# A change to a kernel

A Trainium2 kernel in raw Bass. Each change is traced through the code before it is run; then its result is given, and at the end why.

## The inputs

From the reference program:

~~~python
kernel_name = 'mk_flamingo_gated_d2_seqx_r8_74f243'
~~~

The reference program's inputs, by name, type and shape:

~~~text
x: float32 [32, 128, 128]
ctx_1024: float32 [32, 128, 128]
g_xattn: float32 [2]
g_ffn: float32 [2]
L0_xattn_Wq: float32 [128, 128]
L0_xattn_bq: float32 [128]
L0_xattn_Wk: float32 [128, 128]
L0_xattn_bk: float32 [128]
L0_xattn_Wv: float32 [128, 128]
L0_xattn_bv: float32 [128]
L0_xattn_Wo: float32 [128, 128]
L0_xattn_bo: float32 [128]
L0_ffn_wg1: float32 [128, 32]
L0_ffn_bg1: float32 [32]
L0_ffn_wg2: float32 [32, 40]
L0_ffn_bg2: float32 [40]
L0_ffn_We: float32 [20, 128, 128]
L0_ffn_be: float32 [20, 128]
L1_xattn_Wq: float32 [128, 128]
L1_xattn_bq: float32 [128]
L1_xattn_Wk: float32 [128, 128]
L1_xattn_bk: float32 [128]
L1_xattn_Wv: float32 [128, 128]
L1_xattn_bv: float32 [128]
L1_xattn_Wo: float32 [128, 128]
L1_xattn_bo: float32 [128]
L1_ffn_k0: bool [256, 512]
L1_ffn_k1: bool [512, 512]
L1_ffn_k2: bool [512, 128]
L1_ffn_s0: float32 []
L1_ffn_s1: float32 []
L1_ffn_s2: float32 []
~~~

## The kernel

This version passes the check below. Parts that the changes do not touch are left out, as marked.

~~~python
# ... lines 1 to 4 stand in the diff
F32 = mybir.dt.float32
F16 = mybir.dt.float16
BF16 = mybir.dt.bfloat16
U8 = mybir.dt.uint8
I32 = mybir.dt.int32
ALU = mybir.AluOpType
ACT = mybir.ActivationFunctionType
AX = mybir.AxisListType
SEQS, T, D = 32, 128, 128
GB = 4
GROUPS = SEQS // GB
W = GB * T
H, HD = 16, 8
QUADS, PLACES = 4, 4
# ... lines 19 to 26 left out
NEG = -1e30
EXTRA = 1
NE = 4
NE4 = 8
BUFS = 3
# ... lines 32 to 37 stand in the diff
        self.eng, self.sem, self.n, self.reg, self.stride = eng, sem, 0, None, 0
    def __call__(self, ins):
        self.later(ins)
# ... lines 41 to 44 left out
    def settle(self):
        self.eng.wait_ge(self.sem, self.n if self.reg is None else self.reg * self.stride + self.n)
# ... lines 47 to 51 left out
def build(nc, a, out):
    ctx = ExitStack()
    with ctx:
        def sb(name, shape, dt=F32):
            return ctx.enter_context(nc.sbuf_tensor(name, shape, dt))
# ... lines 57 to 60 left out
        X = sb("X", [T, SEQS + GB * EXTRA, D])
# ... lines 62 to 73 left out
        QS = [sb(f"QS{u}", [D, 4, W], F16) for u in range(2)]
        KS = [sb(f"KS{u}", [D, 4, W], F16) for u in range(2)]
        Qst = [sb(f"Qst{u}", [128, QUADS, W], F16) for u in range(BUFS)]
        Kst = [sb(f"Kst{u}", [128, QUADS, W], F16) for u in range(BUFS)]
        Vpad = [sb(f"Vpad{u}", [T, GB, VH, 32]) for u in range(BUFS)]
        Eq = [sb(f"Eq{k}", [T, QUADS, T]) for k in range(6)]
# ... lines 80 to 91 left out
        GT3 = sb("GT3", [128, GROUPS * W], BF16)
        xs = [Eq[k][:, :, :].rearrange("d i t -> d (i t)") for k in range(4)]
        xs_hi, xs_lo = ([tile[:, part, :] for tile in QS + KS] for part in range(2))
        We_hi = [Qst[0][:, k, :] for k in range(E // SPAN)]
        We_lo = [tile[:, 2, :] for tile in QS + KS]
        yT = sb("yT", [D, W])
        scratch = [XN2T[:, k * W:(k + 1) * W] for k in range(6)]
        zmin, zexp, zmax = ({"q": scratch[2 * k], "k": scratch[2 * k + 1]} for k in range(3))
        den = sb("den", [128, W])
        dens = [den[:, :], On[:, 1, :]]
        E4 = [tile[:, :, :] for tile in Eq] + [Oraw[:, k, :].rearrange("s (i t) -> s i t", i=PLACES) for k in range(2)]
        phiQ = [sb(f"phiQ{u}", [128, W]) for u in range(2)]
# ... lines 104 to 110 stand in the diff
        We = sb("We", [D, E, D])
        beR = sb("beR", [128, D])
        beres = sb("beres", [128, D])
        BE = sb("BE", [128, PARTS, D], BF16)
        bkcut = sb("bkcut", [128, D], BF16)
        BK = sb("BK", [128, D], BF16); ONES = sb("ONES", [128, T], BF16)
        k0 = sb("k0", [D, 2, FF], U8); k1 = sb("k1", [128, FC, FF], U8); k2 = sb("k2", [128, FC, D], U8)
        w0 = sb("w0", [D, FF], F16); w1 = sb("w1", [128, FC, FF], F16); w2 = sb("w2", [128, FC, D], F16)
# ... lines 119 to 125 stand in the diff
        xh, xl = Qst[0][:, 0, :], Qst[0][:, 1, :]
        u0h, u0l, u1h, u1l = (tile[:, :, :] for tile in Kst + Qst[1:2])
        M0, M1, PA0, PA1, PB0, PB1, PO0, PO1 = (bank(n) for n in ("M0", "M1", "PA0", "PA1", "PB0", "PB1", "PO0", "PO1"))
        PA, PB, PO = [PA0, PA1], [PB0, PB1], [PO0, PO1]
# ... lines 130 to 143 stand in the diff
            S[name] = sem(name)
        STACKED = [[sem(f"stacked{u}_quad{q}") for q in range(QUADS)] for u in range(BUFS)]
        PER_QUAD = 16 * 2
        STACKED4 = (GROUPS + 1) // BUFS * PER_QUAD
# ... lines 148 to 150 left out
        LN3 = LN2 + GROUPS
        LN4 = LN3 + GROUPS + EXTRA
        def known(n, least):
            return isinstance(n, int) and n < least
# ... lines 155 to 157 left out
        def uses(n):
            return n // BUFS + 1
# ... lines 160 to 168 left out
        def _(sp):
            xg = a["x"].rearrange("b t d -> t b d")
            sp.dma_start(X[:, 0:2 * GB, :], xg[:, 0:2 * GB, :]).then_inc(S["x_first"], 16)
            sp.dma_start(ctxg[0][:, :], a["ctxT"][:, 0:W]).then_inc(S["ctx0_in0"], 16)
            sp.dma_start(ctxg[1][:, :], a["ctxT"][:, W:2 * W]).then_inc(S["ctx0_in1"], 16)
# ... lines 174 to 179 left out
            sp.dma_start(X[:, 2 * GB:SEQS, :], xg[:, 2 * GB:SEQS, :]).then_inc(S["x_rest"], 16)
            def stack(dst, src, u, q):
                sp.dma_start(dst[u][:, q, :], src[32 * q:32 * q + 32, :, :]).then_inc(STACKED[u][q], 16)
            for n in range(-1, GROUPS + 1):
# ... lines 184 to 201 left out
                if n >= 0 and n + 2 < GROUPS:
                    sp.wait_ge(S["v_ps"], n + 1)
                    sp.dma_start(ctxg[n % 2][:, :], group(a["ctxT"], n + 2, W)).then_inc(S[f"ctx0_in{n % 2}"], 16)
# ... lines 205 to 207 left out
            sp.dma_start(ctxg[0][:, :], a["ctxT"][:, 0:W]).then_inc(S["ctx1_in0"], 16)
            sp.dma_start(ctxg[1][:, :], a["ctxT"][:, W:2 * W]).then_inc(S["ctx1_in1"], 16)
            def next_ctx(n, u):
                sp.wait_ge(S["k3_ps"], n)
                sp.dma_start(ctxg[1 - u][:, :], group(a["ctxT"], n + 1, W)).then_inc(S[f"ctx1_in{1 - u}"], 16)
            def linear_group(n, g, u):
# ... lines 214 to 223 left out
                sp.wait_ge(S["q3_hi"], n + 1)
                sp.wait_ge(S["q3_lo"], n + 1)
# ... lines 226 to 230 left out
            with sp.Fori(0, GROUPS) as n:
                sp.wait_ge(S["out_ready"], n + 1)
                sp.dma_start(og[:, bass.ds(n * GB, GB), :], X[:, bass.ds(n * GB, GB), :]).then_inc(S["out_done"], 16)
            sp.wait_ge(S["out_done"], 16 * GROUPS)
        @block.scalar
        def _(act):
            for dst, src in ((Wq0, "WqT0"), (Wk0, "WkT0"), (Wv0, "WvT0")):
                act.dma_start(dst[:, :], a[src]).then_inc(S["w_attn"], 16)
            for j, src in enumerate(("bq0", "bk0", "bv0")):
                act.dma_start(cols[:, j:j + 1], column(src)).then_inc(S["w_attn"], 16)
# ... lines 241 to 255 stand in the diff
                    act.wait_ge(S["q_ps"], n)
                nc.scalar.copy(xnT[:, :], M0[:, :]).then_inc(S["xnT_ready"], 1)
            def gate_input(n):
                act.wait_ge(S["t2_ps"], n + 1)
                nc.scalar.copy(group(XN2T, n, W), M0[:, :]).then_inc(S["t2_ready"], 1)
            def gate_gelu(n):
# ... lines 262 to 266 left out
                nc.scalar.activation(hT[0:HID, :], M0[0:HID, :], ACT.Gelu, bias=bg1[:, :]).then_inc(S["hid_ready"], 1)
            def gate_exp(n):
                act.wait_ge(S["lmax"], n + 1)
                nc.scalar.activation(PRB[:, :, :].rearrange("t s e -> t (s e)"), LOG[:, :, :].rearrange("t s e -> t (s e)"),
                                     ACT.Exp).then_inc(S["lexp"], 1)
            def weights_scaled(k):
# ... lines 273 to 275 left out
                nc.scalar.activation(span, span, ACT.Copy, scale=SCALE1).then_inc(S["we_scaled"], 1)
            def weights_high(k):
                act.wait_ge(S["we_scaled"], k + 1)
                if k == 0:
                    act.wait_ge(S["pb_ps"], (GROUPS - 1) * 16)
                nc.scalar.copy(We_hi[k].rearrange("d (e n) -> d e n", e=SPLIT), We[:, SPAN * k:SPAN * k + SPLIT, :])\
                  .then_inc(S["we_high"], 1)
            def gates_by_expert(n):
                act.wait_ge(S["gt_ps"], n + 1)
                nc.scalar.copy(group(GT3, n, W), M0[:, :]).then_inc(S["gt_ready"], 1)
            def queries_high(n):
                act.wait_ge(S["q_ps"], n + 1)
                if known(n, 1):
                    act.wait_ge(S["prep_q"], 1)
                else:
                    parts_read((n - 1) % BUFS, uses(n - 1) * PER_QUAD)
                nc.scalar.activation(QS[0][:, 0:3:2, :], M1[:, :].unsqueeze(1).broadcast_to([128, 2, W]),
                                     ACT.Identity, bias=cols[:, 5:6]).then_inc(S["q_hi"], 1)
            def keys_high(n):
                act.wait_ge(S["k_ps"], n + 1)
                nc.scalar.activation(KS[0][:, 0:2, :], M0[:, :].unsqueeze(1).broadcast_to([128, 2, W]),
                                     ACT.Identity, bias=cols[:, 1:2]).then_inc(S["k_hi"], 1)
            def values_by_token(n):
# ... lines 299 to 305 left out
                for i in range(PLACES):
                    at = 32 * i + HD * (i % 3)
# ... lines 308 to 327 left out
            def exponentials(n, pair):
                for c in (2 * pair, 2 * pair + 1):
                    done = n * 16 + c
# ... lines 331 to 385 left out
            def inputs_high(g, e):
                if e % SPAN < SPLIT:
# ... lines 388 to 390 left out
                    nc.scalar.copy(xs_hi[e % SPAN], xs[e % 4]).then_inc(S["xs_high"], 1)
            def mix_group(g, gates, inputs):
# ... lines 393 to 414 left out
                nc.scalar.activation(yT[:, :], PO0[:, :], ACT.Copy, scale=1 / (SCALE1 * SCALE1)).then_inc(S["y3_T"], 1)
# ... lines 416 to 424 left out
            def linear_group(n, g, u):
                def queries_sides():
                    act.wait_ge(S["q3_ps"], n + 1)
                    if n == 0:
                        act.wait_ge(S["prep_rest"], 2)
# ... lines 430 to 456 stand in the diff
                    act.wait_ge(S["k3_phi"], n + 1)
                    if known(n, 2):
# ... lines 459 to 462 left out
                    for i in range(PLACES):
                        at = 40 * i
                        last = nc.scalar.copy(
                            vout[:, :, 0:4 * D].rearrange("t b (q e) -> t b q e", e=D)[:, :, :, at:at + HD],
                            phiK[:, :, :].rearrange("t b (q e) -> t b q e", e=32)[:, :, :, 8 * i:8 * i + HD])
                    last.then_inc(S["k3_ready"], 1)
                def values_high():
                    act.wait_ge(S["v3_ps"], n + 1)
                    parts_read(u, stacked4(n - 2))
                    nc.scalar.activation(KS[u][:, 0:2, :], M0[:, :].unsqueeze(1).broadcast_to([128, 2, W]),
                                         ACT.Identity, bias=cols[:, 4:5]).then_inc(S["v3_hi"], 1)
                for p in range(8):
                    if g is not None:
                        c = 2 * p + 1
                        act.wait_ge(S["p4b_odd"], g * 8 + (p + 1))
                        if not (known(g, 1) and c < NE4):
# ... lines 479 to 505 stand in the diff
                nc.scalar.copy(xh[:, :], M0[:, :]).then_inc(S["x4_hi"], 1)
            def relu_hi(dst, ready, done, n, chunks=range(FC)):
                for f in chunks:
                    act.wait_ge(S[ready], n * FC + (f + 1))
                    nc.scalar.activation(dst[:, f, :], RING[f][:, :], ACT.Relu).then_inc(S[done], 1)
            def mlp_group(n, more):
# ... lines 512 to 515 left out
                if more:
                    ln_norm(n + 2, n + (LN4 + 2), "t4_ps", n + 2)
            x_hi(0)
            ln_norm(1, LN4 + 1, "t4_ps", 1)
# ... lines 520 to 523 left out
            relu_hi(u1h, "l2_ps", "u1_hi", GROUPS - 1)
        @block.gpsimd
        def _(pool):
# ... lines 527 to 540 stand in the diff
                return g_.affine_select(out=e, in_=e, compare_op=ALU.is_ge, fill=0.0, base=0,
                                        pattern=[[0, PLACES], [1, T]], channel_multiplier=-1)
            def power(i):
                pool.wait_ge(S["ln_var"], i + 1)
                if not known(i, 1):
                    pool.wait_ge(S["normed"], i)
                g_.tensor_tensor(rstd[:, :], veps[:, :], halfneg[:, :], ALU.pow).then_inc(S["ln_pow"], 1)
                pool.wait_ge(S["ln_pow"], i * 2 + 1)
                g_.tensor_tensor(moved[:, :], mv[:, :, 0], rstd[:, :], ALU.mult).then_inc(S["ln_pow"], 1)
                pool.wait_ge(S["ln_pow"], i * 2 + 2)
                g_.tensor_tensor(shift[:, :], zeroT[:, :], moved[:, :], ALU.subtract).then_inc(S["ln_rstd"], 1)
            pool.wait_ge(S["eps_const"], 1)
# ... lines 553 to 556 left out
            last.then_inc(S["kq_const"], 1)
# ... lines 558 to 563 left out
            ones.then_inc(S["vpad_clear"], 1)
            def xb_add(bias, g, used, ready):
                if not known(g, 1):
                    pool.wait_ge(S[used], g)
                g_.tensor_tensor(XB[:, :, :], group(X, g), bias[:, :].unsqueeze(1).broadcast_to([T, GB, D]), ALU.add)\
                  .then_inc(S[ready], 1)
            def mixture_constants():
# ... lines 571 to 573 left out
                g_.tensor_tensor(expert_rows[:, :], expert_rows[:, :], idf[:, 64:64 + E], ALU.add).then_inc(S["expert_rows"], 1)
                step(g_.iota(iotaI[:, :], [[-1, E]], base=E, channel_multiplier=0))
                g_.tensor_copy(rank[:, :], iotaI[:, :]).then_inc(S["moe_consts"], 1)
            def weights_low(k):
                if k == 0:
                    for q in range(QUADS):
                        pool.wait_ge(STACKED[(GROUPS - 1) % BUFS][q], uses(GROUPS - 1) * PER_QUAD)
                pool.wait_ge(S["we_high"], k + 1)
                g_.tensor_tensor(We_lo[k].rearrange("d (e n) -> d e n", e=SPLIT), We[:, SPAN * k:SPAN * k + SPLIT, :],
                                 We_hi[k].rearrange("d (e n) -> d e n", e=SPLIT), ALU.subtract).then_inc(S["we_split"], 1)
# ... lines 584 to 607 left out
            for s in range(SLOTS):
                n, p = divmod(s, 8)
                if s >= 8 + LEAD:
                    g, pair = divmod(s - 8 - LEAD, 8)
                    for c in (2 * pair, 2 * pair + 1):
                        pool.wait_ge(S["e_exp"], g * 16 + c + 1)
                        g_.affine_select(out=Eq[c % NE][:, :, :], in_=Eq[c % NE][:, :, :], compare_op=ALU.is_ge, fill=0.0,
                                         base=0, pattern=[[0, QUADS], [1, T]], channel_multiplier=-1)\
# ... lines 616 to 620 left out
                if p == 7 and 2 <= n:
                    if n == 2:
                        pool.wait_ge(S["prep_bo"], 1)
# ... lines 624 to 627 left out
            def mix_group(g, layer_norm=None, at=0):
                for e in range(E):
                    if layer_norm is not None and e == at:
                        power(layer_norm)
                    if e % SPAN < SPLIT:
                        pool.wait_ge(S["xs_high"], g * SPLITS + splits(e))
                        g_.tensor_tensor(xs_lo[e % SPAN], xs[e % 4], xs_hi[e % SPAN], ALU.subtract).then_inc(S["xs_low"], 1)
# ... lines 635 to 638 left out
            mix_group(GROUPS - 1, LN3, 6)
            def linear_group(n, g, u):
                def phi_q():
                    pool.wait_ge(S["q3_exp"], n + 1)
                    pool.wait_ge(S["q3_max"], n + 1)
                    if not known(n, 2):
                        pool.wait_ge(S["p4_den"], n - 1)
# ... lines 646 to 653 stand in the diff
                    if not known(n, 1):
                        pool.wait_ge(S["k3_ready"], n)
                        pool.wait_ge(S["z3_ps"], n)
                    g_.tensor_tensor(phiK[:, :, :].rearrange("t b d -> t (b d)"), zmax["k"], zexp["k"], ALU.add)\
                      .then_inc(S["k3_phi"], 1)
                for p in range(8):
# ... lines 660 to 674 stand in the diff
            attention_schedule(linear_group)
            xb_add(bo1, GROUPS - 1, "x3_ready", "p4_xb")
            with pool.Fori(LN4 + 1, LN4 + GROUPS) as n:
                power(n)
        @block.vector
        def _(dve):
            v = nc.vector
            step = Steps(dve, S["dve_step"])
            def ln_stats(i, at):
                src = group(X, i)
                if not known(at, 1):
                    dve.wait_ge(S["ln_rstd"], at)
                for b in range(GB):
                    last = v.bn_stats(stats[:, b, :], src[:, b, :])
                step(last)
                v.memset(veps[:, :], EPS)
                for b in range(GB):
                    last = v.bn_aggr(mv[:, b, :], stats[:, b, :])
                step(last)
# ... lines 694 to 699 stand in the diff
            s = float(1.0 / np.sqrt(np.float32(HD)))
            v.tensor_scalar_mul(Wq0[:, :], Wq0[:, :], s)
            v.tensor_scalar_mul(cols[:, 5:6], cols[:, 0:1], s).then_inc(S["prep_q"], 1)
            v.tensor_copy(bvrep[:, :], cols[:, 2:3].broadcast_to([D, T])).then_inc(S["bv_rep"], 1)
            def prepare_output():
                v.memset(X[:, SEQS:SEQS + GB, :], 0.0)
                v.memset(beR[:, :], 0.0)
                dve.wait_ge(S["tanh_done"], 1)
                dve.wait_ge(S["w_wo"], W_WO)
                dve.wait_ge(S["bo_ps"], 1)
                v.tensor_scalar_mul(Wo0[:, :], Wo0[:, :], tg[:, 0:1]).then_inc(S["prep_wo"], 1)
                step(v.tensor_tensor(bo0[:, :], bo0[:, :], PO1[:, 0:D], ALU.add))
# ... lines 712 to 718 stand in the diff
                step(v.tensor_scalar_mul(fac[:, 1:2], sg[:, 1:2], 0.25))
                step(v.tensor_tensor(w0[:, :], k0[:, 0, :], k0[:, 1, :], ALU.subtract))
                v.tensor_scalar_mul(w0[:, :], w0[:, :], sg[:, 2:3])
                v.tensor_scalar(w1[:, :, :], k1[:, :, :], fac[:, 1:2], fac[:, 2:3], ALU.mult, ALU.subtract)
                v.tensor_scalar(w2[:, :, :], k2[:, :, :], 2.0, -1.0, ALU.mult, ALU.add)
                step(v.tensor_tensor(sc[:, 0:2], sc[:, 0:2], sg[:, 0:2], ALU.mult))
                step(v.tensor_tensor(fac[:, 0:1], sc[:, 0:1], sc[:, 1:2], ALU.mult))
                step(v.tensor_tensor(fac[:, 0:1], fac[:, 0:1], sc[:, 2:3], ALU.mult))
                step(v.tensor_scalar(fac[:, 0:1], fac[:, 0:1], tg[:, 3:4], 32.0, ALU.mult, ALU.mult))
                step(v.tensor_scalar_mul(beR[:, :], beR[:, :], SCALE1))
                step(v.tensor_copy(BE[:, 0, :], beR[:, :]))
                step(v.tensor_tensor(beres[:, :], beR[:, :], BE[:, 0, :], ALU.subtract))
                step(v.tensor_copy(BE[:, 1, :], beres[:, :]))
# ... lines 732 to 738 stand in the diff
                v.tensor_copy(BK[0:1, :], bkcut[0:1, :])
                step(v.tensor_tensor(bk1[:, :], bk1[:, :], bkcut[:, :], ALU.subtract))
                step(v.tensor_copy(bkcut[:, :], bk1[:, :]))
                v.tensor_copy(BK[32:33, :], bkcut[32:33, :])
                step(v.tensor_tensor(bk1[:, :], bk1[:, :], bkcut[:, :], ALU.subtract))
                v.tensor_copy(BK[64:65, :], bk1[64:65, :]).then_inc(S["prep_rest"], 1)
            def by_token(g):
# ... lines 746 to 748 left out
                heads = lambda ps: ps[:, :].rearrange("t (b q r) -> t b q r", b=GB, q=QUADS)
                first, second = heads(M0), heads(M1)
# ... lines 751 to 755 left out
                v.tensor_tensor(Otok[:, :, :, 3, :], second[:, :, :, 0:HD],
                                rden[:, :, :, 3].unsqueeze(3).broadcast_to([T, GB, QUADS, HD]), ALU.mult).then_inc(S["o_tok"], 1)
# ... lines 758 to 765 left out
            def maxima(n, pair):
# ... lines 767 to 769 left out
                for j in range(2):
                    i = 2 * (pair % 2) + j
                    dve.wait_ge(S["pa_ps"], n * 16 + 2 * pair + j + 1)
                    v.reduce_max(rowmax[:, b, i, :], PA[j][:, :].rearrange("t (q s) -> t q s", q=QUADS), AX.X)\
                     .then_inc(S["pa_free"], 1)
            def maxima_split(n):
                dve.wait_ge(S["pa_free"], 16 * (n + 1))
# ... lines 777 to 911 left out
            def x_lo(n):
                dve.wait_ge(S["x4_hi"], n + 1)
                v.tensor_tensor(xl[:, :], M0[:, :], xh[:, :], ALU.subtract).then_inc(S["x4_lo"], 1)
            def add_y4(g):
                dve.wait_ge(S["p4_xb"], g + 1)
                dve.wait_ge(S["p4_y"], g + 1)
                v.tensor_tensor(group(X, g).rearrange("t b d -> t (b d)"), XB[:, :, :].rearrange("t b d -> t (b d)"),
                                M1[:, :], ALU.add).then_inc(S["x3_ready"], 1)
            def denominators(g, u):
                dve.wait_ge(S["z3_ps"], g + 1)
                v.tensor_tensor(dens[u], phiQ[u][:, :], M0[:, :], ALU.mult).then_inc(S["p4_den"], 1)
            def invert(g, u, lo, hi):
                dve.wait_ge(S["p4_eps"], g + 1)
                step.later(v.reciprocal(dens[u][:, lo * T:hi * T], dens[u][:, lo * T:hi * T]))
            def normalise4(g, u):
# ... lines 927 to 930 left out
                v.tensor_tensor(On[:, 0, :], dens[u], PO[u][:, :], ALU.mult).then_inc(S["p4_o"], 1)
            def linear_group(n, g, u):
                before = g is not None and not known(g, 1)
                def weigh(p):
# ... lines 935 to 938 left out
                    v.tensor_tensor(E4[c % NE4], RING[c % 4][:, :].rearrange("s (i t) -> s i t", i=PLACES),
                                    triT[:, :].unsqueeze(1).broadcast_to([T, PLACES, T]), ALU.mult)\
                     .then_inc(S["p4_aD"], 1)
                def values_low():
# ... lines 943 to 962 stand in the diff
                            ln_stats(0, LN4)
                        if p == 5:
                            ln_stats(1, LN4 + 1)
                        if p >= 6:
                            invert(g, 1 - u, 2 * p - 12, 2 * p - 10)
# ... lines 968 to 970 left out
            def relu_lo(dst, hi, hi_done, done, n, chunks=range(FC)):
                for f in chunks:
                    dve.wait_ge(S[hi_done], n * FC + (f + 1))
                    v.scalar_tensor_tensor(dst[:, f, :], RING[f][:, :], 0.0, hi[:, f, :], ALU.max, ALU.subtract)\
                     .then_inc(S[done], 1)
            relu_lo(u0l, u0h, "u0_hi", "u0_lo", 0)
            add_y4(GROUPS - 1)
            def mlp_out(n):
                dve.wait_ge(S["l3_ps"], n + 1)
                x = group(X, n).rearrange("t b d -> t (b d)")
                v.scalar_tensor_tensor(x, M1[:, :], fac[:, 0:1], x, ALU.mult, ALU.add).then_inc(S["out_ready"], 1)
# ... lines 982 to 997 left out
        def _(pe):
            mm = nc.tensor.matmul
            def transposes(dst, src, done):
                for b in range(GB):
                    last = nc.tensor.transpose(dst[:, b * T:(b + 1) * T], src[:, b, :], idf[:, :])
                last.then_inc(S[done], 1)
            def cols_of(b):
                return slice(b * T, (b + 1) * T)
            pe.wait_ge(S["pool_consts"], 1)
# ... lines 1007 to 1010 left out
            def place_scores(u, p):
                b, first = p // 2, 2 * (p % 2)
                for q in range(QUADS):
                    for j, done in enumerate(("p4b_even", "p4b_odd")):
                        rows = slice(32 * (first + j), 32 * (first + j) + 32)
# ... lines 1016 to 1024 left out
            def gate_transposes(n):
                pe.wait_ge(S["normed"], n + (LN2 + 1))
# ... lines 1027 to 1035 left out
            def gate_hidden(n):
# ... lines 1037 to 1042 left out
                mm(M0[0:HID, :], wg1[:, :], group(XN2T, n, W), start=True, stop=True).then_inc(S["hid_ps"], 1)
            def gate_logits(n):
# ... lines 1045 to 1052 left out
                for b in range(GB):
                    last = mm((M1 if known(n, 1) else PO1)[:, b * E:(b + 1) * E], hT[:, cols_of(b)], wg2[:, :], start=True, stop=True)
                last.then_inc(S["log_ps"], 1)
            def transpose_gates(n):
# ... lines 1057 to 1062 left out
                    pe.wait_ge(S["hid_ready"], n + 2)
                for b in range(GB):
                    last = mm(M0[:, cols_of(b)], G3[:, b, :], idb[:, :], start=True, stop=True)
# ... lines 1066 to 1102 stand in the diff
                    pe.wait_ge(S["v_ready"], n + 1)
                    if known(n, 1):
                        pe.wait_ge(S["prep_bo"], 1)
# ... lines 1106 to 1116 stand in the diff
                if known(n, 1):
                    pe.wait_ge(S["prep_q"], 1)
                elif known(n, 4):
# ... lines 1120 to 1122 left out
                mm(M1[:, :], Wq0[:, :], xnT[:, :], start=True, stop=True).then_inc(S["q_ps"], 1)
            def keys(n):
# ... lines 1125 to 1128 left out
                mm(M0[:, :], Wk0[:, :], ctxg[n % 2][:, :], start=True, stop=True).then_inc(S["k_ps"], 1)
# ... lines 1130 to 1136 left out
            def next_normalised(n):
                pe.wait_ge(S["normed"], n + 1)
# ... lines 1139 to 1178 left out
            def project_out(n):
                pe.wait_ge(S["o_norm"], n + 1)
                if known(n, 1):
                    pe.wait_ge(S["prep_wo"], 1)
# ... lines 1183 to 1185 left out
            pe.wait_ge(S["normed"], 1)
# ... lines 1187 to 1191 left out
            pe.wait_ge(S["bv_rep"], 1)
            mm(PO1[:, 0:D], bvrep[:, :], Wo0[:, :], start=True, stop=True).then_inc(S["bo_ps"], 1)
            for s in range(SLOTS + 1):
# ... lines 1195 to 1216 left out
                    out_by_token(n - 2)
                if p == 7 and 2 <= n:
# ... lines 1219 to 1227 stand in the diff
                if e == 0:
                    pe.wait_ge(S["gt_ready"], g + 1)
                if not (known(g, 1) and e < 4):
                    pe.wait_ge(S["xs_ready"], g * E + (e - 3))
                mm(RING[e % 4][:, :], SELE[:, e, :], group(GT3, g, W), start=True, stop=True).then_inc(S["bc_ps"], 1)
            def mix_group(g, more, inputs):
# ... lines 1234 to 1239 left out
                for e in range(E):
# ... lines 1241 to 1250 left out
                    if not more and e == 14:
                        pe.wait_ge(S["normed"], LN3 + 1)
                        transposes(M0, xn, "t3_ps")
                    k, j = divmod(e, SPAN)
                    if j < SPLIT:
# ... lines 1256 to 1262 left out
                        mm(PO0[:, :], We_hi[k][:, own], xs_lo[j], start=False, stop=False).then_inc(S["xs_used"], 1)
                    else:
                        pe.wait_ge(S["xs_ready"], g * E + (e + 1))
                        mm(PO0[:, :], We[:, e, :], xs[e % 4], start=False, stop=e == E - 1).then_inc(S["xs_used"], 1)
# ... lines 1267 to 1280 left out
            pe.wait_ge(S["pa_free"], GROUPS * 16)
# ... lines 1282 to 1292 left out
            def linear_group(n, g, u):
                ug = 1 - u
                def queries_values():
                    pe.wait_ge(S["t3_ready"], n + 1)
                    if known(n, 1):
                        pe.wait_ge(S["x2_ready"], GROUPS)
# ... lines 1299 to 1304 stand in the diff
                def keys():
                    pe.wait_ge(S["q3_max"], n + 1)
                    pe.wait_ge(S["q3_min"], n + 1)
                    mm(M1[:, :], ONES[:, :], BK[:, :].unsqueeze(1).broadcast_to([128, GB, D]), start=True, stop=False)
                    for b in range(GB):
                        last = mm(M1[:, cols_of(b)], ctxg[u][:, cols_of(b)], Wk1[:, :], start=False, stop=b == GB - 1)
                    last.then_inc(S["k3_ps"], 1)
# ... lines 1312 to 1317 left out
                def next_transposed():
                    pe.wait_ge(S["normed"], n + (LN3 + 1))
                    pe.wait_ge(S["p4_den"], n)
                    transposes(M0, xn, "t3_ps")
                def scores(p):
                    if p == 0:
                        for q in range(QUADS):
                            pe.wait_ge(STACKED[ug][q], stacked4(g))
# ... lines 1326 to 1329 left out
                def weigh_keys(g, ug, pair):
                    for m in (2 * pair, 2 * pair + 1):
                        b, i = m // 4, m % 4
                        pe.wait_ge(S["p4_aP" if m % 2 else "p4_aD"], g * 8 + (pair + 1))
# ... lines 1334 to 1346 left out
                for p in range(8):
# ... lines 1348 to 1352 left out
                    if p == 0 and n is not None:
                        next_transposed()
                    if p == 1 and n is not None:
# ... lines 1356 to 1364 stand in the diff
                        pe.wait_ge(S["p4_den"], GROUPS)
                        transposes(M0, xn, "t4_ps")
                if n is None:
                    for p in range(8 - PAIRS_BEHIND, 8):
                        weigh_keys(g, ug, p)
            def linear_out(g, keys_read):
                pe.wait_ge(S["p4_o"], g + 1)
                pe.wait_ge(S["k3_min"], keys_read)
# ... lines 1373 to 1379 left out
            def mlp_first(n):
                pe.wait_ge(S["x4_lo"], n + 1)
                for f in range(FC):
# ... lines 1383 to 1386 left out
                    mm(RING[f][:, :], w0[:, cols_f], xl[:, :], start=False, stop=True).then_inc(S["l1_ps"], 1)
# ... lines 1388 to 1395 left out
            def mlp_third(n):
                pe.wait_ge(S["u1_lo"], n * FC + FC)
                if known(n, 1):
                    pe.wait_ge(S["x3_ready"], GROUPS)
# ... lines 1400 to 1447 left out
~~~

## The check

Each version is built for the chip and then run in the instruction-level simulator with its race detector on. The run must end, and the outputs must be finite and agree with the reference within bounds. A version can fail by a data race, a semaphore race, a deadlock, NaN or inf, wrong values, a read of memory that it has not written, or a refusal by the build. The simulator fills memory that was never written with NaN and refuses most reads of bytes that still belong to an earlier tile.

## Change 1, to the kernel above

~~~diff
--- before.py
+++ after.py
@@ -1,4 +1,5 @@
 from contextlib import ExitStack
+import math
 import numpy as np
 import concourse.bass as bass
 from concourse import mybir
@@ -32,6 +33,7 @@
 LEAD = 4
 SLOTS = 8 * GROUPS + LEAD + 8
 VH = 16
+ROWS = 32
 SCALE1 = 32.0
 class Steps:
     def __init__(self, eng, sem):
@@ -104,7 +106,7 @@
         phiK = sb("phiK", [T, GB, D])
         Wq0 = sb("Wq0", [D, D]); Wk0 = sb("Wk0", [D, D]); Wv0 = sb("Wv0", [D, D]); Wo0 = sb("Wo0", [D, D])
         Wq1 = sb("Wq1", [D, D]); Wk1 = sb("Wk1", [D, D]); Wv1 = sb("Wv1", [D, D]); Wo1 = sb("Wo1", [D, D])
-        cols = sb("cols", [128, 8])
+        cols = sb("cols", [128, 10])
         bvrep = sb("bvrep", [D, T])
         bo0 = sb("bo0", [T, D]); bo1 = sb("bo1", [T, D]); bk1 = sb("bk1", [T, D])
         wg1 = sb("wg1", [D, HID]); bg1 = sb("bg1", [HID, 1]); wg2 = sb("wg2", [HID + 1, E])
@@ -119,7 +121,9 @@
         gates = sb("gates", [128, 4]); tg = sb("tg", [128, 4])
         sc = sb("sc", [128, 3]); sg = sb("sg", [128, 3]); fac = sb("fac", [128, 3])
         idf = sb("idf", [128, 128]); idb = sb("idb", [128, 128], BF16); idh = sb("idh", [128, 128], F16)
-        maskA = sb("maskA", [T, T], BF16)
+        later_keys = sb("later_keys", [T, ROWS], BF16); later_rows = sb("later_rows", [T, PLACES * (T + ROWS)], BF16)
+        unit = sb("unit", [T, ROWS]); place = sb("place", [T, 1])
+        rampI = sb("rampI", [T, ROWS], I32); ramp = sb("ramp", [T, 2, ROWS])
         triT = sb("triT", [T, T])
         SELE = sb("SELE", [128, E, 128], BF16); expert_rows = sb("expert_rows", [128, E])
         iotaI = sb("iotaI", [T, E], I32); rank = sb("rank", [T, E])
@@ -130,14 +134,14 @@
         RING = [PB0, PB1, PA0, PA1]
         S = {}
         for name in ("x_first x_rest w_attn w_rest w_wo gates_in "
-                     "pool_consts expert_rows vpad_clear kq_const eps_const prep_q prep_wo prep_bo tanh_done bv_rep bo_ps "
+                     "pool_consts mask_consts expert_rows vpad_clear kq_const eps_const prep_q prep_wo prep_bo tanh_done bv_rep bo_ps "
                      "ctx0_in0 ctx0_in1 ctx1_in0 ctx1_in1 ln_var ln_pow ln_rstd normed dve_step pool_step "
                      "xnT_ps xnT_ready q_ps q_hi q_lo k_ps k_hi k_lo v_ps v_ready "
                      "pa_ps pa_free m_split m_ps m_T m_in0 m_in1 m_in2 "
                      "pb_ps e_exp e_masked pv_done o_raw ot_ps o_tok on_ps o_norm y_ps x1_ready xb_ready "
                      "t2_ps t2_ready hid_ps hid_ready log_ps lmax lexp gates_done moe_consts "
                      "gt_ps gt_ready bc_ps xs_ready xs_high xs_low xs_used we_scaled we_high we_split y3_T y3_tps x2_ready prep_rest "
-                     "t3_ps t3_ready q3_ps q3_min q3_exp q3_max q3_phi q3_hi q3_wide q3_lo "
+                     "t3_ps t3_ready q3_ps q3_min q3_exp q3_max q3_phi q3_hi q3_lo "
                      "v3_ps v3_hi v3_lo k3_ps k3_min k3_exp k3_max k3_phi k3_ready z3_ps vclear "
                      "p4b_even p4b_odd p4_aD p4_cp p4_aP p4_pv p4_den p4_eps p4_o p4_y x3_ready p4_xb "
                      "t4_ps x4_hi x4_lo l1_ps u0_hi u0_lo l2_ps u1_hi u1_lo l3_ps out_ready out_done").split():
@@ -241,15 +245,16 @@
             def parts_read(u, count):
                 for q in range(QUADS):
                     act.wait_ge(STACKED[u][q], count)
-            def ln_norm(i, at, read, reads):
+            def ln_norm(i, at, read, reads, lo=0, hi=GB):
                 act.wait_ge(S["ln_rstd"], at + 1)
                 if reads is not None:
                     act.wait_ge(S[read], reads)
                 src = group(X, i)
-                for b in range(GB):
+                for b in range(lo, hi):
                     last = nc.scalar.activation(xn[:, b, :], src[:, b, :], ACT.Identity, bias=shift[:, b:b + 1],
                                                 scale=rstd[:, b:b + 1])
-                last.then_inc(S["normed"], 1)
+                if hi == GB:
+                    last.then_inc(S["normed"], 1)
             def normalised_t(n, count):
                 act.wait_ge(S["xnT_ps"], count)
                 if not known(n, 1):
@@ -430,27 +435,24 @@
                     else:
                         act.wait_ge(S["q3_phi"], n)
                     nc.scalar.activation(zmin["q"], M1[:, :], ACT.Relu, bias=cols[:, 6:7], scale=-1.0).then_inc(S["q3_min"], 1)
-                    nc.scalar.activation(zmax["q"], M1[:, :], ACT.Relu, bias=cols[:, 3:4]).then_inc(S["q3_max"], 1)
+                    nc.scalar.activation(zmax["q"], M1[:, :], ACT.Relu, bias=cols[:, 8:9], scale=SCALE1)\
+                      .then_inc(S["q3_max"], 1)
                 def queries_exp():
                     act.wait_ge(S["q3_min"], n + 1)
-                    if n:
-                        act.wait_ge(S["q3_lo"], n)
-                    nc.scalar.activation(zexp["q"], zmin["q"], ACT.Exp, scale=-1.0).then_inc(S["q3_exp"], 1)
+                    nc.scalar.activation(zexp["q"], zmin["q"], ACT.Exp, bias=cols[:, 9:10], scale=-1.0).then_inc(S["q3_exp"], 1)
                 def q_hi():
                     act.wait_ge(S["q3_phi"], n + 1)
-                    nc.scalar.activation(QS[u][:, 0:3:2, :], phiQ[u][:, :].unsqueeze(1).broadcast_to([128, 2, W]), ACT.Copy,
-                                         scale=SCALE1).then_inc(S["q3_hi"], 1)
-                    nc.scalar.activation(zexp["q"], phiQ[u][:, :], ACT.Copy, scale=SCALE1).then_inc(S["q3_wide"], 1)
-                def keys_sides():
-                    act.wait_ge(S["k3_ps"], n + 1)
+                    nc.scalar.copy(QS[u][:, 0:3:2, :], phiQ[u][:, :].unsqueeze(1).broadcast_to([128, 2, W]))\
+                      .then_inc(S["q3_hi"], 1)
+                def keys_max():
+                    act.wait_ge(S["k3_min"], n + 1)
                     if n:
                         act.wait_ge(S["k3_phi"], n)
-                    nc.scalar.activation(zmin["k"], M1[:, :], ACT.Relu, scale=-1.0).then_inc(S["k3_min"], 1)
                     nc.scalar.activation(zmax["k"], M1[:, :], ACT.Relu).then_inc(S["k3_max"], 1)
                 def keys_exp():
                     act.wait_ge(S["k3_min"], n + 1)
-                    nc.scalar.activation(zexp["k"], zmin["k"], ACT.Exp, scale=-1.0).then_inc(S["k3_exp"], 1)
-                def denominators_eps():
+                    nc.scalar.activation(zexp["k"], zmin["k"], ACT.Exp).then_inc(S["k3_exp"], 1)
+                def denominators_eps(n, u):
                     act.wait_ge(S["p4_den"], n + 1)
                     nc.scalar.activation(dens[u], dens[u], ACT.Identity, bias=cols[:, 7:8]).then_inc(S["p4_eps"], 1)
                 def place_keys():
@@ -479,27 +481,29 @@
                             act.wait_ge(S["p4_pv"], g * 16 + (c + 1 - NE4))
                         nc.scalar.copy(E4[c % NE4].rearrange("s i t -> s (i t)"), RING[c % 4][:, :])\
                           .then_inc(S["p4_cp"], 1)
+                    if p == 0 and g is not None:
+                        denominators_eps(g, 1 - u)
                     if n is None:
                         if p == 4:
                             ln_norm(0, LN4, None, None)
                         continue
-                    if p == 0 and not known(n, 1):
+                    if p == 0 and n:
                         linear_t(n, n + 1)
                     if p == 1:
                         queries_sides()
+                    if p == 2:
                         values_high()
-                    if p == 2:
                         queries_exp()
                     if p == 3:
+                        ln_norm(n + 1, n + (LN3 + 1), "t3_ps", n + 1, 0, 2)
+                    if p == 4:
+                        keys_max()
+                        keys_exp()
                         q_hi()
-                        keys_sides()
-                    if p == 4:
-                        keys_exp()
+                    if p == 5:
+                        ln_norm(n + 1, n + (LN3 + 1), "t3_ps", n + 1, 2, GB)
                     if p == 6:
                         place_keys()
-                    if p == 7:
-                        denominators_eps()
-                        ln_norm(n + 1, n + (LN3 + 1), "t3_ps", n + 1)
             attention_schedule(linear_group)
             def x_hi(n):
                 act.wait_ge(S["t4_ps"], n + 1)
@@ -527,14 +531,12 @@
             g_ = nc.gpsimd
             step = Steps(pool, S["pool_step"])
             g_.memset(idf[:, :], 0.0)
-            g_.memset(maskA[:, :], 0.0)
             step(g_.memset(triT[:, :], 1.0))
             step(g_.affine_select(out=idf[:, :], in_=idf[:, :], compare_op=ALU.not_equal, fill=1.0, base=0,
                                   pattern=[[-1, 128]], channel_multiplier=1))
-            g_.affine_select(out=maskA[:, :], in_=maskA[:, :], compare_op=ALU.is_ge, fill=NEG, base=0,
-                             pattern=[[-1, T]], channel_multiplier=1)
             g_.affine_select(out=triT[:, :], in_=triT[:, :], compare_op=ALU.is_ge, fill=0.0, base=0,
                              pattern=[[1, T]], channel_multiplier=-1)
+            g_.iota(rampI[:, :], [[1, ROWS]], base=0, channel_multiplier=0)
             g_.tensor_copy(idb[:, :], idf[:, :])
             g_.tensor_copy(idh[:, :], idf[:, :]).then_inc(S["pool_consts"], 1)
             def mask_causal(e):
@@ -646,8 +648,7 @@
                     g_.tensor_tensor(phiQ[u][:, :], zmax["q"], zexp["q"], ALU.add).then_inc(S["q3_phi"], 1)
                 def queries_low():
                     pool.wait_ge(S["q3_hi"], n + 1)
-                    pool.wait_ge(S["q3_wide"], n + 1)
-                    g_.tensor_tensor(QS[u][:, 1, :], zexp["q"], QS[u][:, 0, :], ALU.subtract).then_inc(S["q3_lo"], 1)
+                    g_.tensor_tensor(QS[u][:, 1, :], phiQ[u][:, :], QS[u][:, 0, :], ALU.subtract).then_inc(S["q3_lo"], 1)
                 def phi_k():
                     pool.wait_ge(S["k3_exp"], n + 1)
                     pool.wait_ge(S["k3_max"], n + 1)
@@ -660,15 +661,16 @@
                     if g is not None:
                         pool.wait_ge(S["p4_cp"], g * 8 + (p + 1))
                         mask_causal(E4[(2 * p + 1) % NE4]).then_inc(S["p4_aP"], 1)
-                    if p == 2 and n is not None:
+                    if p == 1 and n is not None:
+                        power(n + (LN3 + 1))
+                    if p == 2 and g is not None and g:
+                        xb_add(bo1, g - 1, "x3_ready", "p4_xb")
+                    if p == 3 and n is not None:
                         phi_q()
-                    if p == 3 and not known(g, 1) and g is not None:
-                        xb_add(bo1, g - 1, "x3_ready", "p4_xb")
-                    if p == 4 and n is not None:
+                    if p == 5 and n is not None:
+                        phi_k()
+                    if p == 6 and n is not None:
                         queries_low()
-                        phi_k()
-                    if p == 5 and n is not None:
-                        power(n + (LN3 + 1))
                     if p == 3 and n is None:
                         power(LN4)
             pool.wait_ge(S["prep_rest"], 1)
@@ -694,6 +696,20 @@
                 v.tensor_tensor(veps[:, :], veps[:, :], mv[:, :, 1], ALU.add).then_inc(S["ln_var"], 1)
             v.memset(halfneg[:, :], -0.5)
             v.memset(zeroT[:, :], 0.0).then_inc(S["eps_const"], 1)
+            v.memset(later_rows[:, :], 0.0)
+            dve.wait_ge(S["pool_consts"], 1)
+            step(v.reduce_sum(unit[:, :], idf[:, :].rearrange("p (c k) -> p k c", k=ROWS), AX.X))
+            v.tensor_copy(ramp[:, 0, :], rampI[:, :])
+            step(v.tensor_copy(ramp[:, 1, :], rampI[:, :]))
+            step(v.memset(ramp[:, 1, ROWS - 1:ROWS], -1.0))
+            step(v.tensor_tensor(ramp[:, 1, :], ramp[:, 1, :], unit[:, :], ALU.mult))
+            step(v.reduce_sum(place[:, :], ramp[:, 1, :], AX.X))
+            v.tensor_scalar(later_keys[:, :], ramp[:, 0, :], place[:, :], NEG, ALU.is_gt, ALU.mult)
+            v.tensor_copy(later_rows[:, :].rearrange("p (c z) -> p c z", z=T + ROWS)[:, :, 0:ROWS - 1],
+                           unit[:, 0:ROWS - 1].unsqueeze(1).broadcast_to([T, PLACES, ROWS - 1]))
+            for c in range(1, PLACES):
+                filled = v.tensor_copy(later_rows[:, c * T:c * T + ROWS * c], unit[:, ROWS - 1:ROWS].broadcast_to([T, ROWS * c]))
+            filled.then_inc(S["mask_consts"], 1)
             dve.wait_ge(S["x_first"], 16)
             ln_stats(0, 0)
             dve.wait_ge(S["w_attn"], W_ATTN)
@@ -712,7 +728,7 @@
                 v.tensor_scalar_mul(bo0[:, :], bo0[:, :], tg[:, 0:1]).then_inc(S["prep_bo"], 1)
             def prepare_rest():
                 dve.wait_ge(S["w_rest"], W_REST)
-                v.tensor_scalar(Wo1[:, :], Wo1[:, :], tg[:, 1:2], 1 / SCALE1, ALU.mult, ALU.mult)
+                v.tensor_scalar_mul(Wo1[:, :], Wo1[:, :], tg[:, 1:2])
                 v.tensor_scalar_mul(bo1[:, :], bo1[:, :], tg[:, 1:2]).then_inc(S["prep_rest"], 1)
                 v.tensor_scalar_mul(sg[:, 2:3], sg[:, 0:1], 2.0)
                 v.tensor_scalar_mul(fac[:, 2:3], sg[:, 1:2], 0.125)
@@ -732,7 +748,9 @@
                 step(v.tensor_tensor(beres[:, :], beres[:, :], BE[:, 1, :], ALU.subtract))
                 step(v.tensor_copy(BE[:, 2, :], beres[:, :]))
                 v.tensor_scalar_mul(cols[:, 6:7], cols[:, 3:4], -1.0)
-                v.memset(cols[:, 7:8], 1e-6)
+                v.memset(cols[:, 7:8], SCALE1 * 1e-6)
+                v.tensor_scalar_mul(cols[:, 8:9], cols[:, 3:4], SCALE1)
+                v.memset(cols[:, 9:10], math.log(SCALE1))
                 v.memset(ONES[:, :], 1.0)
                 v.memset(BK[:, :], 0.0)
                 step(v.tensor_copy(bkcut[:, :], bk1[:, :]))
@@ -943,20 +961,30 @@
                     dve.wait_ge(S["v3_hi"], n + 1)
                     v.scalar_tensor_tensor(KS[u][:, 2, :], M0[:, :], cols[:, 4:5], KS[u][:, 0, :], ALU.add, ALU.subtract)\
                      .then_inc(S["v3_lo"], 1)
+                def keys_min():
+                    dve.wait_ge(S["k3_ps"], n + 1)
+                    if n:
+                        dve.wait_ge(S["k3_exp"], n)
+                    v.tensor_scalar_min(zmin["k"], M1[:, :], 0.0).then_inc(S["k3_min"], 1)
                 for p in range(8):
                     if g is not None:
                         weigh(p)
-                    if p == 2 and n is not None:
+                    if p == 0 and n is not None:
+                        ln_stats(n + 1, n + (LN3 + 1))
+                    if before and p == 1:
+                        invert(g - 1, u, 0, 1)
+                        invert(g - 1, u, 1, 2)
+                    if before and p == 2:
+                        invert(g - 1, u, 2, 3)
+                    if p == 3 and n is not None:
                         values_low()
-                    if before and p < 4:
-                        invert(g - 1, u, p, p + 1)
+                        keys_min()
                     if before and p == 4:
+                        invert(g - 1, u, 3, 4)
                         normalise4(g - 1, u)
-                    if p == 5 and n is not None:
-                        ln_stats(n + 1, n + (LN3 + 1))
-                    if before and p == 6:
+                    if before and p == 7:
                         add_y4(g - 1)
-                    if p == 6 and n is not None:
+                    if p == 7 and n is not None:
                         denominators(n, u)
                     if n is None:
                         if p == 1:
@@ -1066,37 +1094,48 @@
                 last.then_inc(S["gt_ps"], 1)
             PAIRS_BEHIND = 2
             def masked(n, pair):
-                for j in range(2):
-                    done = n * 16 + 2 * pair + j
+                done = n * 16 + 2 * pair
+                if done == 0:
+                    pe.wait_ge(S["mask_consts"], 1)
+                else:
+                    pe.wait_ge(S["pa_free"], done)
+                for c in range(PLACES):
+                    for j in range(2):
+                        i = 2 * (pair % 2) + j
+                        rows = slice(ROWS * i, ROWS * i + ROWS)
+                        mm(PA[j][:, :].rearrange("t (q s) -> t q s", q=QUADS)[:, :, ROWS * c:ROWS * c + ROWS],
+                           later_rows[rows, c * T:c * T + T], later_keys[rows, :].unsqueeze(1).broadcast_to([ROWS, QUADS, ROWS]),
+                           start=c == 0, stop=False, tile_position=(rows.start, 0))
+            def maxima_score(n, pair, q, j):
+                u, b, i = n % BUFS, pair // 2, 2 * (pair % 2) + j
+                rows = slice(ROWS * i, ROWS * i + ROWS)
+                last = mm(PA[j][:, q * T:(q + 1) * T], Qst[u][rows, q, cols_of(b)], Kst[u][rows, q, cols_of(b)],
+                          start=False, stop=q == QUADS - 1, tile_position=(rows.start, 0))
+                if q == QUADS - 1:
+                    last.then_inc(S["pa_ps"], 1)
+            def key_score(n, pair, q, j):
+                u, b, i = n % BUFS, pair // 2, 2 * (1 - pair % 2) + j
+                rows = slice(ROWS * i, ROWS * i + ROWS)
+                last = mm(PB[j][:, q * T:(q + 1) * T], Kst[u][rows, q, cols_of(b)], Qst[u][rows, q, cols_of(b)],
+                          start=True, stop=True, tile_position=(rows.start, 0))
+                if q == QUADS - 1:
+                    last.then_inc(S["pb_ps"], 1)
+            def slot_scores(maxima, keys):
+                if maxima and maxima[1] == 0:
+                    for q in range(QUADS):
+                        pe.wait_ge(STACKED[maxima[0] % BUFS][q], uses(maxima[0]) * PER_QUAD)
+                if keys:
+                    if keys[1] == 0:
+                        pe.wait_ge(S[f"m_in{keys[0] % BUFS}"], uses(keys[0]) * 64)
+                    done = keys[0] * 16 + 2 * keys[1]
                     if done >= 2:
-                        pe.wait_ge(S["pa_free"], done - 1)
-                    mm(PA[j][:, :], idb[:, :], maskA[:, :].unsqueeze(1).broadcast_to([T, QUADS, T]), start=True, stop=False)
-            def maxima_scores(n, pair):
-                u, b, first = n % BUFS, pair // 2, 2 * (pair % 2)
-                if pair == 0:
-                    for q in range(QUADS):
-                        pe.wait_ge(STACKED[u][q], uses(n) * PER_QUAD)
+                        pe.wait_ge(S["e_exp"], done)
                 for q in range(QUADS):
                     for j in range(2):
-                        rows = slice(32 * (first + j), 32 * (first + j) + 32)
-                        last = mm(PA[j][:, q * T:(q + 1) * T], Qst[u][rows, q, cols_of(b)], Kst[u][rows, q, cols_of(b)],
-                                  start=False, stop=q == QUADS - 1, tile_position=(rows.start, 0))
-                        if q == QUADS - 1:
-                            last.then_inc(S["pa_ps"], 1)
-            def key_scores(n, pair):
-                u, b, first = n % BUFS, pair // 2, 2 * (pair % 2)
-                if pair == 0:
-                    pe.wait_ge(S[f"m_in{u}"], uses(n) * 64)
-                done = n * 16 + 2 * pair
-                if done >= 2:
-                    pe.wait_ge(S["e_exp"], done)
-                for q in range(QUADS):
-                    for j in range(2):
-                        rows = slice(32 * (first + j), 32 * (first + j) + 32)
-                        last = mm(PB[j][:, q * T:(q + 1) * T], Kst[u][rows, q, cols_of(b)], Qst[u][rows, q, cols_of(b)],
-                                  start=True, stop=True, tile_position=(rows.start, 0))
-                        if q == QUADS - 1:
-                            last.then_inc(S["pb_ps"], 1)
+                        if maxima:
+                            maxima_score(*maxima, q, j)
+                        if keys:
+                            key_score(*keys, q, j)
             def weigh_values(n, pair):
                 b = pair // 2
                 if pair == 0:
@@ -1106,11 +1145,11 @@
                     else:
                         pe.wait_ge(S["o_raw"], n)
                 for j in range(2):
-                    c, i = 2 * pair + j, 2 * (pair % 2) + j
+                    c, i = 2 * pair + j, 2 * (1 - pair % 2) + j
                     pe.wait_ge(S["e_masked"], n * 16 + c + 1)
                     for q in range(QUADS):
                         last = mm(PO[i // 3][32 * q:32 * q + 32, cols_of(b)], Vpad[n % BUFS][:, b, PLACES * q + i, :],
-                                  Eq[c % NE][:, q, :], start=i % 3 == 0, stop=i >= 2, tile_position=(0, 32 * q))
+                                  Eq[c % NE][:, q, :], start=i >= 2, stop=i % 2 == 1, tile_position=(0, 32 * q))
                     last.then_inc(S["pv_done"], 1)
             def queries(n):
                 pe.wait_ge(S["xnT_ready"], n + 1)
@@ -1219,9 +1258,7 @@
                     out_by_feature(n - 2)
                 if n < GROUPS:
                     masked(n, p)
-                    maxima_scores(n, p)
-                if 8 + LEAD <= s < SLOTS:
-                    key_scores(*divmod(s - 8 - LEAD, 8))
+                slot_scores((n, p) if n < GROUPS else None, divmod(s - 8 - LEAD, 8) if 8 + LEAD <= s < SLOTS else None)
                 if 9 + LEAD <= s:
                     weigh_values(*divmod(s - 9 - LEAD, 8))
             def spread_gate(g, e):
@@ -1299,6 +1336,8 @@
                     else:
                         pe.wait_ge(S["k3_min"], n)
                         pe.wait_ge(S["k3_max"], n)
+                    if n >= 3:
+                        pe.wait_ge(S["x3_ready"], n - 2)
                     mm(M1[:, :], Wq1[:, :], xnT[:, :], start=True, stop=True).then_inc(S["q3_ps"], 1)
                     pe.wait_ge(S[f"ctx1_in{u}"], (n // 2 + 1) * 16)
                     mm(M0[:, :], Wv1[:, :], ctxg[u][:, :], start=True, stop=True).then_inc(S["v3_ps"], 1)
@@ -1356,9 +1395,9 @@
                         queries_values()
                     if p == 2 and n is not None:
                         keys()
-                    if p == 5 and not known(g, 1):
+                    if p == 6 and not known(g, 1):
                         linear_out(g - 1, GROUPS if n is None else n + 1)
-                    if p == 6 and n is not None:
+                    if p == 7 and n is not None:
                         key_sums()
                     if p == 6 and n is None:
                         pe.wait_ge(S["normed"], LN4 + 1)
~~~

### Trace

**1. Hunks in order.**
- Import of `math`; `ROWS = 32`; `cols` 8 to 10 columns.
- `maskA` replaced by `later_keys`, `later_rows`, `unit`, `place`, `rampI`, `ramp`.
- Semaphore `mask_consts` added, `q3_wide` removed.
- `ln_norm` gains `lo, hi`.
- ACT layer 2: `zmax["q"]`, `zexp["q"]` and `q_hi` rescaled; `keys_sides` becomes `keys_max`; `denominators_eps` moves one group later; places shuffled.
- Pool: `iota` for `maskA`; `queries_low` reads `phiQ`; order changed.
- DVE: mask build; `Wo1` loses 1/32; `cols` 7 to 9; `keys_min` added; places moved.
- PE: `masked` by row tiles into PA0/PA1; maxima and key scores interleaved; PO start flags; `x3_ready` wait; `linear_out` to p 6, `key_sums` to p 7.

**2. Do the mask values come out right?** `unit[p,k]` is 1 where p%32 = k. `place` is p%32, or -1 for p%32 = 31. So `later_keys[r,k]` is NEG for k > r when r < 31, and NEG everywhere for r = 31. The view with z = 160 starts at 160c = 128c + 32c, so block c holds `unit` at t = 32c..32c+30. For c = 3 this ends at 510, below 512; all 640 columns exist. The fill sets row 31 for t < 32c. For t = 40, c = 1: row 8 gives NEG for s' > 8, thus s > 40. For c = 2: row 31 gives NEG throughout. For c = 0: zero. Each entry gets NEG at most once.

**3. Build order on DVE.** `unit` waits on `pool_consts`, whose increment sits on the last Pool copy, behind `iota` in GpSimd's FIFO; core k writes and later completes its own partitions, and completion joins all eight. Every dependent DVE pair has a `step` between, including `memset` of `ramp[:,1,31]` after the copy and `place` before its use as a scalar. The `later_rows` memset precedes several settled steps; the diagonal and fill regions are disjoint (160..190 against 128..159). PE waits `mask_consts` when `done == 0`.

**4. PSUM bits in `masked`.** c = 0 writes columns 0..31 of each q with `start`; c = 1..3 do not. The Trainium skill's page on PSUM says that `first_mm` clears the bits of the whole bank on the written quadrants, and a matmul without it overwrites where the bit is clear. So c = 1..3 overwrite, then scores add. Do different row tiles meet in one bank? PA[j] sees only tile i = 2*(pair%2)+j in a pair; the next pair waits `pa_free >= done`, both reads. For pair 1, done = 2. The bank is quiet.

**5. Interleaved scores.** Key pair at slot s is (p+4)%8, the same parity as p, so maxima use row groups {0,1} and keys {2,3}, in PA and PB. PB reuse waits `e_exp >= done` before either matmul. Stacked and `m_in` waits survive. Could the earlier position of these waits block? At s = 12 the key waits `m_in0` before maxima (1,4). The producers need group 0's maxima, ended at slot 7; the exact slots of the `m_ps` to `m_in` path are left out. `e_exp` for the prior pair comes from scores issued a slot before.

**6. PO order.** Even pair: i = 2 starts PO0, i = 3 starts and stops PO1. Odd pair: i = 0 and 1 add to PO0, i = 1 stops. Only one open group exists per bank and quadrant, and clearing bits leaves the earlier b columns' data intact. PO1 is now written in pair 0, behind `prep_bo` for n = 0; that increment follows the DVE read of PO1. Later groups wait `o_raw`; the reads behind it are left out. `Vpad` uses the same i, and Eq slots stay by c.

**7. Scaling.** zmax = Relu(32q + 32b), zexp = exp(min + ln 32), so phi is 32 times. Denominator and eps are 32 times, numerator 32 times as before; the ratio needs no 1/32, and `Wo1` drops it. `cols` 8 and 9 are written before the second `prep_rest`, which ACT awaits at n = 0.

**8. Removed waits.** `zexp["q"]` lost the `q3_lo` wait; its only other-engine reader is `phi_q`, covered by `q3_phi >= n`. `phiQ[u]` is now read by `q_hi` and `queries_low`; `phi_q(n)` waits `q3_max` n+1, after ACT's `q_hi(n-2)`, and `queries_low(n-2)` is on Pool, covered by Pool's own `ln_pow` waits in `power` at p 1. `QS[u]` rewriting follows `parts_read` at p 2.

**9. Keys across two engines.** DVE writes `zmin["k"]` after `k3_ps` and after `k3_exp >= n`. ACT reads M1 only after `k3_min >= n+1`, so the two readers never collide. `zmax["k"]` and `zexp["k"]` wait `k3_phi >= n`. exp(min(k,0)) matches the sign change.

**10. M1 and M0.** `linear_out(n-2)` writes M1 at p 6; `add_y4` reads it at p 7. Next q3 in M1 waits `x3_ready >= n-2`: at n = 3 that is 1, add_y4(0) having run at n = 2. `linear_out` waits `k3_min >= n+1`; the companion line for `k3_max` is left out. M0: v3 is read by ACT, then DVE, and likely `key_sums` follows `k3_ready`, which lies behind `k3_max`, `k3_min` and, on DVE, `values_low`.

**11. Layer norm and progress.** At n: stats DVE p 0, power Pool p 1, halves ACT p 3 and 5, one `normed` increment. Power(i) waits `normed >= i`, so rstd survives both halves. At n = 7, group 8 is the extra zeroed X. Chain p 1..7: q3 (PE 1), exp (ACT 2), phi_q (Pool 3), keys_min (DVE 3), q_hi (ACT 4), phi_k (Pool 5), place (ACT 6), key sums (PE 7), denominators (DVE 7), eps (ACT 0 next), invert two groups on. Each wait points to an earlier place. `xb_add` at p 2 needs `x3_ready` g-1 from the prior group's p 7. With n = None, eps(7) at p 0 precedes inverts at p 6.

**12. Space.** About 1.6 KiB more per partition; the total cannot be formed.

**13. Weighing.** No fault follows from the printed lines. The riskiest new access is the partial-bank `start` in `masked`, closed by the whole-bank clear with `start=c == 0`; residual doubt is in the left-out `m_in` slots and `k3_max` wait. The forecast is a pass.

Verdict before the run: it passes the check (chance of passing: 77 in 100).

### Result

The version passed the check. It also gave the right result on a Trainium2 chip.

## Why change 1 passed

A near version failed with a data race:

~~~text
PsumBankConflict: PSUM bank conflict (core 0): Activation READ(M1) and the earlier DVE READ(M1) both use PSUM bank 1, partitions 0-31, and nothing orders them: the earlier instruction is DVE instruction #821 and engine Activation is only synchronized with DVE instructions through #809.
Prior Instruction I-4158 : DVE TensorScalarPtr wait:S[k3_ps]>=1 out=[dt.float32@XN2T_set+512:[[4096, 128], [1, 512]]] in=[dt.float32@M1_set:[[512, 128], [1, 512]], 0] op0=AluOpType.min reverse0=False op1=AluOpType.bypass reverse1=False apply_transpose=False is_tensor_scalar_addr=False is_scalar_tensor_tensor=False is_tensor_tensor_scan=False negate_second_output=False  update:S[k3_min]++1
[cut]
~~~

From that version to this one:

~~~diff
--- before.py
+++ after.py
@@ -446,5 +446,5 @@
                       .then_inc(S["q3_hi"], 1)
                 def keys_max():
-                    act.wait_ge(S["k3_ps"], n + 1)
+                    act.wait_ge(S["k3_min"], n + 1)
                     if n:
                         act.wait_ge(S["k3_phi"], n)
@@ -496,9 +496,9 @@
                         queries_exp()
                     if p == 3:
-                        keys_max()
                         ln_norm(n + 1, n + (LN3 + 1), "t3_ps", n + 1, 0, 2)
                     if p == 4:
+                        keys_max()
+                        keys_exp()
                         q_hi()
-                        keys_exp()
                     if p == 5:
                         ln_norm(n + 1, n + (LN3 + 1), "t3_ps", n + 1, 2, GB)
~~~

The risky spot is the key feature map, now split over two engines that both read M1. DVE does `v.tensor_scalar_min(zmin["k"], M1[:, :], 0.0).then_inc(S["k3_min"], 1)`, and ACT's `keys_max` reads the same bank with Relu. What keeps it right is the first line of `keys_max`, `act.wait_ge(S["k3_min"], n + 1)`: ACT starts its read only after DVE's read for that group has completed.

The near version had `act.wait_ge(S["k3_ps"], n + 1)` there. Both engines then waited only for the matmul, so nothing ordered the two reads. Its message shows this: the DVE instruction #821 (I-4158) is the `min` on M1 with `wait:S[k3_ps]>=1` and update `S[k3_min]`, and ACT was synchronized with DVE only through #809. The ACT side is cut; it is likely the Relu of `keys_max` at n = 0.

The rule that two reads may conflict comes from the message. The Trainium skill's PSUM page agrees: two different engines on one bank and quadrant collide, "ScalarE-read with VectorE-read included". In the next group, q3 writes M1 only after `k3_min` and `k3_max` reach n, so both reads have ended. The near version on a chip: not run.

The trace in hindsight. Step 9 decided it, with the true cause: "ACT reads M1 only after `k3_min >= n+1`".

Step 5 is false in "maxima use row groups {0,1} and keys {2,3}": that holds for even pairs; for odd pairs maxima use {2,3} and keys {0,1}. They still stay disjoint.

Step 11 is false in "Each wait points to an earlier place": `denominators` at p 7 waits for `z3_ps`, which `key_sums` gives at p 7 of the same group.

Step 10's "key_sums follows k3_ready" rested on left-out lines and is false: `key_sums` waits for `k3_phi` and `v3_lo`. Steps 5, 6 and 10 also named left-out lines: the `m_in` slots, the reads behind `o_raw` and the companion `k3_max` wait. The result settles these doubts for this version, in the simulator and in the chip run.

To carry over. When a change splits one PSUM consumer over ScalarE and VectorE, check that one engine's read waits on the other engine's completion and not only on the matmul's semaphore, because two reads of one bank and quadrant also conflict.
